# Graph attention and edge MLP messages over edges sorted by source

A Trainium2 kernel in raw Bass, and a series of changes to it. Each change is traced through the code, then its result is given.

The kernel pads 200000 edges to 196 groups of 1024 and sorts them by source node: one-hot matmuls count the edges and look up start positions, `rank` adds the place within a group, and indirect DMAs scatter the records to DRAM. Segment scans form attention weights over the sorted records, and a message stage takes 208 groups of four pairs of tiles through a gather, an edge product, a Relu and a one-hot sum into `agg`. The output stage multiplies by `w2` and adds the product to `x2`. Each stage is a block in which the sync, gpsimd, vector, scalar and tensor queues run on their own, with buffers mostly doubled and indexed by `par`, and counts on semaphores order their reuse. `pairs` keeps the first two groups outside its loop, so that `first` and `freed` can omit the waits that those groups do not need.

## The inputs

The reference program's inputs, by name, type and shape:

~~~text
x: float32 [6250, 128]
src: int32 [200000]
dst: int32 [200000]
edge_attr_64: float32 [200000, 64]
L0_gnn_W: float32 [128, 128]
L0_gnn_att: float32 [1, 4, 64]
L0_gnn_bias: float32 [128]
L1_gnn_W1: float32 [320, 256]
L1_gnn_b1: float32 [256]
L1_gnn_W2: float32 [256, 128]
L1_gnn_b2: float32 [128]
~~~

## The kernel

This version passes the check below. Parts that the changes do not touch are left out, as marked.

~~~python
from contextlib import ExitStack
import concourse.bass as bass
from concourse import mybir
F32 = mybir.dt.float32
BF16 = mybir.dt.bfloat16
I32 = mybir.dt.int32
ALU = mybir.AluOpType
ACT = mybir.ActivationFunctionType
X = mybir.AxisListType.X
P = 128
NODES, EDGES = 6250, 200000
D, HEADS, OC, ED, HID = 128, 4, 32, 64, 256
NB = -(-NODES // P)
NODES_P = NB * P
G = 8
GE = G * P
NG = -(-EDGES // GE)
EDGES_P = NG * GE
PAIR = 2 * P
NPAIR = (EDGES_P + NB * (PAIR - 1)) // PAIR
SLOTS = NPAIR * PAIR
TILES = SLOTS // P
NGS = TILES // G
EPS = 1e-5
SLOPE = 0.2
F_KEY, F_LOW, F_DST, F_SD, REC = ED, ED + 1, ED + 2, ED + 3, ED + 8
FILL = 26
HF = HEADS + 1
assert NPAIR % 4 == 0 and TILES % (2 * FILL) == 0 and NG % 2 == 0 and NGS % 2 == 0
def pairs(eng, body, n):
    body(0, 0)
    body(1, 1)
    with eng.Fori(1, n // 2) as i:
        body(i * 2, 0)
        body(i * 2 + 1, 1)
    if n % 2:
        body(n - 1, 0)
def first(k, n=1):
    return isinstance(k, int) and k < n
def freed(eng, sem, k, per=1):
    if not first(k, 2):
        eng.wait_ge(sem, (k - 1) * per)
# ... lines 43 to 49 left out
def row(ap, *dims):
    return ap.unsqueeze(1).to_broadcast(list(dims))
def col(ap, *dims):
    return ap.unsqueeze(len(dims) - 1).to_broadcast(list(dims))
def build(nc, x, src, dst, ea, W, att, bias, W1, b1, W2, b2, out):
    dram = lambda name, shape, dt: nc.dram_tensor(name, shape, dt).ap()
# ... lines 56 to 66 left out
    with ExitStack() as top:
        def sb(name, shape, dt, ctx=top):
            return ctx.enter_context(nc.sbuf_tensor(name, shape, dt))
        def pb(name, ctx, dt=F32):
            return ctx.enter_context(nc.psum_tensor(name, [P, 2048 // (4 if dt == F32 else 2)], dt))
        def sem(name):
            return top.enter_context(nc.semaphore(name))
# ... lines 74 to 85 left out
        def normed_product(block, ctx, tag, xs, wx, ncol, ready, evacuate, follow=None):
# ... lines 87 to 97 left out
            def _(v):
                link = Chain(v, s_ch)
                ready(v)
                link(v.tensor_reduce(st[:, 0, :], xs[:, :, :], X, ALU.add))
                link(v.tensor_scalar(st[:, 1, :], st[:, 0, :], 1.0 / D, None, ALU.mult))
                link(v.tensor_tensor(cent[:, :, :], xs[:, :, :], col(st[:, 1, :], P, NB, D), ALU.subtract))
                link(v.tensor_tensor(sq[:, :, :], cent[:, :, :], cent[:, :, :], ALU.mult))
                link(v.tensor_reduce(st[:, 2, :], sq[:, :, :], X, ALU.add))
                v.tensor_scalar(st[:, 3, :], st[:, 2, :], 1.0 / D, EPS, ALU.mult, ALU.add).then_inc(s_var, 1)
                v.wait_ge(s_std, 1)
                link(v.reciprocal(st[:, 1, :], st[:, 0, :]))
                def normed(b, par):
                    freed(v, s_t, b)
                    v.tensor_scalar(hb[:, par, :], cent[:, bass.ds(b, 1), :].rearrange("p o d -> p (o d)"),
                                    st[:, 1, bass.ds(b, 1)], 0.0, ALU.mult, ALU.max).then_inc(s_h, 1)
                    if follow and not first(b):
                        follow(v, b - 1, 1 - par, s_ev)
                pairs(v, normed, NB)
                if follow:
                    follow(v, NB - 1, (NB - 1) % 2, s_ev)
            @block.tensor
            def _(pe):
                ready(pe)
                def product(b, par):
                    pe.wait_ge(s_h, b + 1)
                    freed(pe, s_hT, b)
                    pe.transpose(tp[par][:, 0:P], hb[:, par, :], ident[:, :]).then_inc(s_t, 1)
                    pe.wait_ge(s_hT, b + 1)
                    freed(pe, s_ev, b)
                    pe.matmul(mp[par][:, 0:ncol], hT[:, par, :], wx[:, 0:ncol], start=True, stop=True).then_inc(s_mm, 1)
                pairs(pe, product, NB)
            @block.scalar
            def _(act):
                act.wait_ge(s_var, 1)
                act.activation(st[:, 0, :], st[:, 3, :], ACT.Sqrt).then_inc(s_std, 1)
                def moved(b, par):
                    act.wait_ge(s_t, b + 1)
                    freed(act, s_mm, b)
                    act.activation(hT[:, par, :], tp[par][:, 0:P], ACT.Copy).then_inc(s_hT, 1)
                    act.wait_ge(s_mm, b + 1)
                    evacuate(act, b, par, mp[par], s_ev)
                pairs(act, moved, NB)
        with ExitStack() as edges:
# ... lines 141 to 149 left out
            with ExitStack() as ctx:
# ... lines 151 to 166 left out
                def _(sp):
                    sp.dma_start(xs[:, :, :], x.rearrange("(b p) d -> p b d", p=P)).then_inc(s_in, 16)
                    sp.dma_start(wx[:, 0:D], W).then_inc(s_in, 16)
                    sp.dma_start(attb[:, :, :, :].rearrange("p h s c -> p (h s c)"),
                                 att.rearrange("o h c -> o (h c)").to_broadcast([P, 2 * HEADS * OC])).then_inc(s_in, 16)
                    sp.dma_start(ints[:, 0, :, :], src_v).then_inc(s_int, 16)
                    sp.dma_start(ints[:, 1, :, :], dst_v).then_inc(s_int, 16)
                    sp.wait_ge(s_pad, 2)
                    for k in range(8):
                        n = TILES * HF // 8
                        sp.dma_start(head_d[0:SLOTS, :].rearrange("(p c) f -> p (c f)", p=P)[:, k * n:(k + 1) * n],
                                     zero[:, :]).then_inc(s_fill, 16)
                    rows = rec_d.rearrange("(p k c) f -> k p (c f)", p=P, c=FILL)
                    with sp.Fori(0, TILES // FILL) as k:
                        sp.dma_start(rows[bass.ds(k, 1), :, :].rearrange("o p n -> (o p) n"),
                                     pad[:, :, :].rearrange("p c f -> p (c f)")).then_inc(s_fill, 16)
                    sp.wait_ge(s_low, 1)
                    sp.dma_start(low_src_v, low_src[:, :, :]).then_inc(s_lowst, 16)
                    sp.dma_start(low_dst_v, low_dst[:, :, :]).then_inc(s_lowst, 16)
                    sp.wait_ge(s_lowst, 32)
                    sp.wait_ge(s_fill, 16 * (8 + TILES // FILL))
                @block.gpsimd
                def _(pool):
                    pool.iota(iota_i[:, :], [[1, P]], base=0, channel_multiplier=0).then_inc(s_iota, 1)
                    pool.iota(part_i[:, :], [[0, 1]], base=0, channel_multiplier=1).then_inc(s_iota, 1)
                    pool.memset(ones[:, :], 1.0).then_inc(s_iota, 1)
                    pool.memset(pad[:, :, :], 0.0).then_inc(s_iota, 1)
                    pool.memset(zero[:, :], 0.0).then_inc(s_pad, 1)
                    pool.wait_ge(s_iota, 4)
                    pool.memset(pad[:, :, F_KEY:F_DST + 1], -1.0).then_inc(s_pad, 1)
                @block.vector
                def _(v):
# ... lines 199 to 205 left out
                    link(v.tensor_scalar(ident[:, :], iota[:, :], part[:, 0:1], None, ALU.is_equal))
                    v.wait_ge(s_in, 48)
                    for s in range(2):
                        v.tensor_tensor(wa[:, s, :, :], wx[:, 0:D].rearrange("p (h c) -> p h c", h=HEADS),
# ... lines 210 to 223 left out
                def ready(eng):
                    eng.wait_ge(s_wx, 1)
                    eng.wait_ge(s_in, 48)
                def evacuate(act, b, par, ps, moved):
                    if not first(b, 2):
# ... lines 229 to 238 left out
                def _(act):
                    act.wait_ge(s_hs[0], 16 * (NB - NB // 2))
                    act.wait_ge(s_hs[1], 16 * (NB // 2))
            with ExitStack() as ctx:
# ... lines 243 to 248 left out
                def _(v):
                    v.memset(cnt[:, :, :], 0.0).then_inc(s_cnt, 1)
                    def add(g, par):
                        v.wait_ge(s_hist, g + 1)
                        v.wait_ge(s_cnt, g + 1)
                        v.tensor_tensor(cnt[:, :, :].rearrange("p s a -> p (s a)"), cnt[:, :, :].rearrange("p s a -> p (s a)"),
                                        hist[par][:, 0:G * NB], ALU.add).then_inc(s_cnt, 1)
                    def onehot(g, par):
                        freed(v, s_hist, g)
                        v.tensor_tensor(oh_low[:, par, :, :], col(low_src[:, bass.ds(g, 1), :].rearrange("p o j -> p (o j)"), P, G, P),
                                        row(iota_b[:, :], P, G, P), ALU.is_equal)
                        v.tensor_tensor(oh_high[:, par, :, :], col(high_src[:, bass.ds(g, 1), :].rearrange("p o j -> p (o j)"), P, G, NB),
                                        row(iota_b[:, 0:NB], P, G, NB), ALU.is_equal).then_inc(s_oh, 1)
                        if not first(g):
                            add(g - 1, 1 - par)
                    pairs(v, onehot, NG)
                    add(NG - 1, (NG - 1) % 2)
                @block.tensor
                def _(pe):
                    def count(g, par):
                        pe.wait_ge(s_oh, g + 1)
                        if not first(g, 2):
                            pe.wait_ge(s_cnt, g)
                        for j in range(G):
                            mm = pe.matmul(hist[par][:, j * NB:(j + 1) * NB], oh_low[:, par, j, :], oh_high[:, par, j, :],
                                           start=True, stop=True)
                        mm.then_inc(s_hist, 1)
                    pairs(pe, count, NG)
            with ExitStack() as ctx:
# ... lines 278 to 288 left out
                @block.gpsimd
                def _(pool):
                    pool.iota(pair_i[:, :], [[1, NPAIR]], base=0, channel_multiplier=0).then_inc(s_pi, 1)
                @block.vector
                def _(v):
# ... lines 294 to 318 left out
                    v.wait_ge(s_pi, 1)
                    v.tensor_scalar(pair_f[:, :], pair_i[:, :], t[:, 0, 0:1], None, ALU.is_ge).then_inc(s_ge, 1)
                    v.wait_ge(s_bp, 1)
                    half = NPAIR // 2
# ... lines 323 to 325 left out
                def _(pe):
                    pe.wait_ge(s_deg, 1)
                    pe.matmul(sums[:, 0:NB], above[:, :], deg[:, :], start=True, stop=True).then_inc(s_sum, 1)
                    pe.matmul(sums[:, NB:2 * NB], ones[:, :], deg[:, :], start=True, stop=True).then_inc(s_sum, 1)
                    pe.wait_ge(s_ge, 1)
                    half = NPAIR // 2
                    for k in range(2):
                        mm = pe.matmul(bp[k][0:1, 0:half], ones[0:NB, 0:1], pair_f[0:NB, k * half:(k + 1) * half],
                                       start=True, stop=True)
                    mm.then_inc(s_bp, 1)
            with ExitStack() as ctx:
                oh_low = sb("c_oh_low", [P, 2, G, P], BF16, ctx)
                oh_high = sb("c_oh_high", [P, 2, G, NB], BF16, ctx)
                oh_dst = sb("c_oh_dst", [P, 2, G, NB], BF16, ctx)
                src_row = sb("src_row", [P, 2, P, G], I32, ctx)
                lsrc_row = sb("lsrc_row", [P, 2, P, G], BF16, ctx)
                ldst_row = sb("ldst_row", [P, 2, P, G], BF16, ctx)
                ohT_src = sb("ohT_src", [P, 2, P, G], F32, ctx)
                ohT_dst = sb("ohT_dst", [P, 2, P, G], F32, ctx)
                same = sb("same", [P, G, P], F32, ctx)
                rank = sb("rank", [P, 2, G], F32, ctx)
                pick = sb("pick", [P, G, NB], F32, ctx)
                picked = sb("picked", [P, G], F32, ctx)
                pick_sd = sb("pick_sd", [P, G, HEADS, NB], F32, ctx)
                place = sb("place", [P, 2, G], I32, ctx)
                rec = sb("rec", [P, 2, G, REC], F32, ctx)
                hist = [pb(f"c_hist{k}", ctx) for k in range(2)]
                pos_ps = [pb(f"pos_ps{k}", ctx) for k in range(2)]
                sd_ps = [pb(f"sd_ps{k}", ctx) for k in range(4)]
                s_ld = [sem(f"group_loaded{k}") for k in range(2)]
                s_sc = [sem(f"group_scattered{k}") for k in range(2)]
                s_z, s_oh, s_ohT, s_eq = sem("rec_zeroed"), sem("onehot_ready"), sem("onehotT_ready"), sem("rank_ready")
                s_hist, s_tab, s_pos, s_sd = sem("hist_ready"), sem("table_moved"), sem("start_looked_up"), sem("score_looked_up")
                s_pick, s_picked, s_picksd, s_rec = sem("start_masked"), sem("start_picked"), sem("score_masked"), sem("record_ready")
                s_heads, s_go = sem("heads_scattered"), sem("scatter_begun")
                s_lb = sem("load_begun")
                block = ctx.enter_context(nc.Block())
                @block.sync
                def _(sp):
                    def load(g, par):
                        if not first(g, 2):
                            sp.wait_ge(s_sc[par], (g - par) * (8 * G))
                            sp.sem_inc(s_lb, 1)
                            sp.wait_ge(s_eq, g - 1)
                        one = bass.ds(g, 1)
                        sp.dma_start(rec[:, par, :, 0:ED], ea_v[one, :, :, :].rearrange("o p j f -> (o p) j f")).then_inc(s_ld[par], 16)
                        for to, of in ((src_row, src), (lsrc_row, low_src_d), (ldst_row, low_dst_d)):
                            sp.dma_start(to[:, par, :, :].rearrange("p q j -> p (q j)"),
                                         of.rearrange("(g e) -> g e", e=GE)[one, :].to_broadcast([P, GE])).then_inc(s_ld[par], 16)
                    sp.wait_ge(s_z, 1)
                    pairs(sp, load, NG)
                @block.gpsimd
                def _(pool):
                    for a in range(NB):
                        pool.indirect_dma_start(head_d, bass.IndirectOffsetOnAxis(ap=head_i[:, a:a + 1], axis=0),
                                                head[:, a, :], None).then_inc(s_heads, 16)
                    def scatter(g, par):
                        pool.wait_ge(s_rec, g + 1)
                        pool.wait_ge(s_ld[par], (g - par) * 32 + 64)
                        pool.sem_inc(s_go, 1)
                        for j in range(G):
                            pool.indirect_dma_start(rec_d, bass.IndirectOffsetOnAxis(ap=place[:, par, j:j + 1], axis=0),
                                                    rec[:, par, j, :], None).then_inc(s_sc[par], 16)
                    pairs(pool, scatter, NG)
                    pool.wait_ge(s_heads, 16 * NB)
                    pool.wait_ge(s_sc[0], 8 * G * NG)
                    pool.wait_ge(s_sc[1], 8 * G * NG)
                @block.vector
                def _(v):
                    v.memset(rec[:, :, :, :], 0.0).then_inc(s_z, 1)
                    def prepare(g, par):
                        one = bass.ds(g, 1)
                        tile = lambda a: a[:, one, :].rearrange("p o j -> p (o j)")
                        freed(v, s_hist, g)
                        v.tensor_tensor(oh_low[:, par, :, :], col(tile(low_src), P, G, P), row(iota_b[:, :], P, G, P), ALU.is_equal)
                        v.tensor_tensor(oh_high[:, par, :, :], col(tile(high_src), P, G, NB), row(iota_b[:, 0:NB], P, G, NB),
                                        ALU.is_equal).then_inc(s_oh, 1)
                        v.wait_ge(s_ld[par], (g - par) * 32 + 64)
                        if not first(g, 2):
                            v.wait_ge(s_sd, (g - 1) * 4)
                        v.tensor_scalar(ohT_src[:, par, :, :], lsrc_row[:, par, :, :], part[:, 0:1], None, ALU.is_equal)
                        v.tensor_scalar(ohT_dst[:, par, :, :], ldst_row[:, par, :, :], part[:, 0:1], None,
                                        ALU.is_equal).then_inc(s_ohT, 1)
                        v.tensor_tensor(oh_dst[:, par, :, :], col(tile(high_dst), P, G, NB), row(iota_b[:, 0:NB], P, G, NB), ALU.is_equal)
                        if not first(g):
                            v.wait_ge(s_eq, g)
                        for j in range(G):
                            eq = v.scalar_tensor_tensor(out=same[:, j, :], in0=src_row[:, par, :, j],
                                                        scalar=src_f[:, one, j:j + 1].rearrange("p o j -> p (o j)"),
                                                        in1=below[:, :], op0=ALU.is_equal, op1=ALU.mult,
                                                        accum_out=rank[:, par, j:j + 1])
                        eq.then_inc(s_eq, 1)
                        if not first(g):
                            v.wait_ge(s_hist, g)
                            v.wait_ge(s_pos, g)
                            if not first(g, 2):
# ... lines 422 to 424 left out
                    def finish(g, par):
# ... lines 426 to 429 left out
                        v.tensor_tensor(pick[:, :, :], pos_ps[par][:, 0:G * NB].rearrange("p (j a) -> p j a", j=G),
                                        oh_high[:, par, :, :], ALU.mult).then_inc(s_pick, 1)
                        for q in range(4):
                            v.wait_ge(s_sd, g * 4 + (q + 1))
                            if q == 0 and not first(g):
                                v.wait_ge(s_rec, g)
                            for k in range(2):
                                ins = v.tensor_tensor(
                                    pick_sd[:, 2 * q + k, :, :],
                                    sd_ps[q][:, k * HEADS * NB:(k + 1) * HEADS * NB].rearrange("p (h a) -> p h a", h=HEADS),
                                    row(oh_dst[:, par, 2 * q + k, :], P, HEADS, NB), ALU.mult)
                            ins.then_inc(s_picksd, 1)
                        v.wait_ge(s_pick, g + 1)
                        v.tensor_reduce(picked[:, :], pick[:, :, :], X, ALU.add).then_inc(s_picked, 1)
                        v.wait_ge(s_picksd, g * 4 + 4)
                        v.tensor_reduce(rec[:, par, :, F_SD:F_SD + HEADS], pick_sd[:, :, :, :], X, ALU.add)
                        for f, of in ((F_KEY, src_f), (F_LOW, low_src), (F_DST, dst_f)):
                            v.tensor_copy(rec[:, par, :, f], of[:, one, :].rearrange("p o j -> p (o j)"))
                        v.wait_ge(s_picked, g + 1)
                        v.wait_ge(s_eq, g + 1)
                        v.tensor_tensor(place[:, par, :], picked[:, :], rank[:, par, :], ALU.add).then_inc(s_rec, 1)
                    v.wait_ge(s_z, 1)
                    prepare(0, 0)
                    prepare(1, 1)
                    finish(0, 0)
# ... lines 455 to 465 left out
                def _(pe):
                    def look_up(g, par):
# ... lines 468 to 473 left out
                        mm.then_inc(s_hist, 1)
                        pe.wait_ge(s_ohT, g + 1)
                        if not first(g):
                            pe.wait_ge(s_tab, g)
# ... lines 478 to 482 left out
                        for q in range(4):
                            if not first(g):
                                pe.wait_ge(s_picksd, (g - 1) * 4 + (q + 1))
                            for k in range(2):
                                mm = pe.matmul(sd_ps[q][:, k * HEADS * NB:(k + 1) * HEADS * NB], ohT_dst[:, par, :, 2 * q + k],
                                               tab_sd[:, :, :].rearrange("p h a -> p (h a)"), start=True, stop=True)
                            mm.then_inc(s_sd, 1)
                    pairs(pe, look_up, NG)
        with ExitStack() as soft:
            S = TILES
# ... lines 493 to 496 left out
            with ExitStack() as ctx:
# ... lines 498 to 513 left out
                NSCAN = 5
# ... lines 515 to 517 left out
                def _(sp):
                    sp.dma_start(fld[:, :, :], recs[:, :, F_KEY:F_SD + HEADS]).then_inc(s_in, 16)
                    sp.dma_start(hd[:, :, :], head_d[0:SLOTS, :].rearrange("(p c) f -> p c f", p=P)).then_inc(s_in, 16)
                    sp.wait_ge(s_e0, 1)
                    sp.dma_start(edge[1:P, 0:1], recs[0:P - 1, S - 1, F_KEY:F_KEY + 1],
                                 allow_slow_non_contiguous=True).then_inc(s_in, 16)
                    sp.dma_start(edge[0:P - 1, 1:2], recs[1:P, 0, F_KEY:F_KEY + 1],
                                 allow_slow_non_contiguous=True).then_inc(s_in, 16)
                    sp.wait_ge(s_lr, 1)
                    sp.dma_start(low_row_d.rearrange("(p c) -> p c", p=P), lowrow[:, :]).then_inc(s_ls, 16)
                    sp.wait_ge(s_ls, 16)
                @block.tensor
                def _(pe):
                    for k in range(NSCAN):
                        pe.wait_ge(s_endr, k + 1)
                        pe.transpose(tps[0][0:HF, 0:P], ends[:, 0, :], ident[:, :])
                        pe.transpose(tps[1][0:HF, 0:P], ends[:, 1, :], ident[:, :]).then_inc(s_endt, 1)
                        pe.wait_ge(s_carr, k + 1)
                        pe.transpose(tps[2][:, 0:HF], carT[:, 1:P + 1], ident[0:HF, 0:HF]).then_inc(s_cart, 1)
                @block.scalar
                def _(act):
                    for n in range(2):
                        act.wait_ge(s_mr, n + 1)
                        if n == 0:
                            e = act.activation(al[:, :, :], al[:, :, :], ACT.Exp)
                        else:
                            e = act.activation(sc[:, :, :], sc[:, :, :], ACT.Exp, scale=-1.0)
                        e.then_inc(s_exp, 1)
                @block.vector
                def _(v):
# ... lines 548 to 551 left out
                    v.wait_ge(s_e0, 1)
                    v.wait_ge(s_in, 64)
                    key = fld[:, :, 0]
                    v.tensor_tensor(fwd[:, 1:S], fld[:, 1:S, 0], fld[:, 0:S - 1, 0], ALU.is_equal)
# ... lines 556 to 560 left out
                    def segments(k, outs, datas, op, back):
# ... lines 562 to 574 left out
                        if back:
                            link(v.memset(carT[:, P:P + 1], 0.0))
                            v.tensor_tensor_scan(carT[:, 0:P][:, ::-1], endsT[:, 1, ::-1], endsT[:, 0, ::-1], 0.0,
                                                 ALU.mult, op).then_inc(s_carr, 1)
                        else:
                            link(v.memset(carT[:, 1:2], 0.0))
                            v.tensor_tensor_scan(carT[:, 2:P + 2], endsT[:, 1, :], endsT[:, 0, :], 0.0,
                                                 ALU.mult, op).then_inc(s_carr, 1)
                        v.wait_ge(s_cart, k + 1)
                        link(v.tensor_copy(car[:, :], tps[2][:, 0:HF]))
# ... lines 585 to 616 left out
            with ExitStack() as ctx:
# ... lines 618 to 625 left out
                def _(v):
                    def weigh(g, par):
                        tile = lambda a: a[:, bass.ds(g * G, G)]
                        freed(v, s_acc, g)
                        v.tensor_tensor(oh_high[:, par, :, :], col(tile(high_dst), P, G, NB), row(iota_b[:, 0:NB], P, G, NB),
                                        ALU.is_equal).then_inc(s_hi, 1)
                        v.tensor_tensor(oh_low[:, par, :, :], col(tile(low_dst), P, G, P), row(iota_b[:, :], P, G, P), ALU.is_equal)
                        v.wait_ge(s_hi, g + 1)
                        for h in range(HEADS):
                            ins = v.tensor_tensor(oh_w[:, par, :, h, :], oh_high[:, par, :, :],
                                                  col(al[:, h, bass.ds(g * G, G)], P, G, NB), ALU.mult)
                        ins.then_inc(s_w, 1)
                    pairs(v, weigh, NGS)
                    v.wait_ge(s_acc, NGS)
                    v.tensor_copy(wgt[:, :, :].rearrange("p h a -> p (h a)"), acc[:, 0:HEADS * NB]).then_inc(s_out, 1)
                @block.tensor
                def _(pe):
                    def gather(g, par):
                        pe.wait_ge(s_w, g + 1)
                        for j in range(G):
                            mm = pe.matmul(acc[:, 0:HEADS * NB], oh_low[:, par, j, :],
                                           oh_w[:, par, j, :, :].rearrange("p h a -> p (h a)"),
                                           start=first(g) and j == 0, stop=isinstance(g, int) and g == NGS - 1 and j == G - 1,
                                           skip_group_check=True)
                        mm.then_inc(s_acc, 1)
                    pairs(pe, gather, NGS)
        pn = sb("pn", [P, NB, 3, HID], BF16)
        with ExitStack() as ctx:
# ... lines 654 to 660 left out
            with ExitStack() as c2:
# ... lines 662 to 664 left out
                def _(sp):
                    sp.dma_start(x2[:, :, :], x.rearrange("(b p) d -> p b d", p=P)).then_inc(s_in, 16)
                    sp.dma_start(hh[:, :, :], h_d.rearrange("(b p) d -> p b d", p=P)).then_inc(s_in, 16)
                    sp.dma_start(bias_b[:, :], bias.rearrange("(o f) -> o f", o=1).to_broadcast([P, D])).then_inc(s_in, 16)
                    sp.dma_start(b1_b[:, :], b1.rearrange("(o f) -> o f", o=1).to_broadcast([P, HID])).then_inc(s_in, 16)
                    sp.dma_start(w1[:, :, :], W1[0:2 * D, :].rearrange("(s d) f -> d s f", s=2)).then_inc(s_in, 16)
                    sp.wait_ge(s_in, 80)
                @block.vector
                def _(v):
                    link = Chain(v, s_ch)
                    v.wait_ge(s_in, 80)
                    for h in range(HEADS):
                        sl = hh[:, :, h * OC:(h + 1) * OC]
                        ins = v.tensor_tensor(sl, sl, col(wgt[:, h, :], P, NB, OC), ALU.mult)
                    link(ins)
                    link(v.tensor_tensor(hh[:, :, :], hh[:, :, :], row(bias_b[:, :], P, NB, D), ALU.add))
                    v.tensor_tensor(x2[:, :, :], x2[:, :, :], hh[:, :, :], ALU.add).then_inc(s_x2, 1)
                    v.wait_ge(s_x2, 1)
# ... lines 683 to 687 left out
            def _(sp):
                sp.dma_start(x2_d.rearrange("(b p) d -> p b d", p=P), x2[:, :, :]).then_inc(s_xs, 16)
                sp.wait_ge(s_xs, 16)
# ... lines 691 to 712 left out
                v.wait_ge(s_pm, b + 1)
                v.tensor_copy(part3(2), p).then_inc(s_p3, 1)
            normed_product(block, ctx, "l1_", x2, w1f, 2 * HID, ready, evacuate, split)
            @block.scalar
            def _(act):
                act.wait_ge(s_qs[0], 16 * (NB - NB // 2))
                act.wait_ge(s_qs[1], 16 * (NB // 2))
        agg = sb("agg", [P, NB, HID], F32)
        with ExitStack() as ctx:
            PG, LAG = G // 2, 1
            w1c = sb("w1c", [ED, HID], F32, ctx)
            rec = sb("g_rec", [P, 2, G, REC], F32, ctx)
            lrow = sb("g_lrow", [P, 2, GE], BF16, ctx)
            ohT = sb("g_ohT", [P, 2, G // 2, P, 2], BF16, ctx)
            oh = sb("g_oh", [P, 2, G, P], F32, ctx)
            idx_f = sb("g_idx_f", [P, G], F32, ctx)
            idx = sb("g_idx", [P, 2, G], I32, ctx)
            qg = sb("g_q", [P, 2, G, HID], F32, ctx)
            eaT = sb("g_eaT", [ED, 2, G, P], F32, ctx)
            hid = sb("g_hid", [P, G, HID], F32, ctx)
            tp = [pb(f"g_tp{k}", ctx) for k in range(2)]
            hp = [pb(f"g_hp{k}", ctx) for k in range(4)]
            ap = [pb(f"g_ap{k}", ctx) for k in range(2)]
            s_w = sem("w1c_loaded")
            s_ld = [sem(f"g_loaded{k}") for k in range(2)]
            s_q = [sem(f"g_gathered{k}") for k in range(2)]
            s_if, s_idx, s_oh, s_az = sem("g_idx_f"), sem("g_idx_ready"), sem("g_onehot_ready"), sem("agg_zeroed")
            s_tp, s_eaT, s_hp, s_pre = sem("g_turned"), sem("g_eaT_ready"), sem("g_product"), sem("g_pre_ready")
            s_hid, s_ap, s_agg, s_go2 = sem("g_hidden_ready"), sem("g_pair_summed"), sem("g_added"), sem("gather_begun")
            s_tb, s_lb = sem("g_turn_begun"), sem("g_load_begun")
            block = ctx.enter_context(nc.Block())
            @block.sync
            def _(sp):
                sp.dma_start(w1c[:, :], W1[2 * D:2 * D + ED, :]).then_inc(s_w, 16)
                def load(g, par):
                    if not first(g, 2):
                        sp.wait_ge(s_oh, g - 1)
                        sp.sem_inc(s_lb, 1)
                        sp.wait_ge(s_tp, (g - 1) * 2)
                    one = bass.ds(g, 1)
                    sp.dma_start(rec[:, par, :, :].rearrange("p (u k) f -> p u (k f)", k=2),
                                 rec_d.rearrange("(g u p k) f -> g p u (k f)", p=P, k=2, u=PG)[one, :, :, :]
                                 .rearrange("o p u f -> (o p) u f")).then_inc(s_ld[par], 16)
                    sp.dma_start(lrow[:, par, :], low_row_d.rearrange("(g e) -> g e", e=GE)[one, :]
                                 .to_broadcast([P, GE])).then_inc(s_ld[par], 16)
                pairs(sp, load, NGS)
            @block.gpsimd
            def _(pool):
                def gather(g, par):
                    pool.wait_ge(s_idx, g + 1)
                    if not first(g, 2):
                        pool.wait_ge(s_hid, (g - 1) * G)
                    pool.sem_inc(s_go2, 1)
                    for j in range(G):
                        pool.indirect_dma_start(qg[:, par, j, :], None, q_d,
                                                bass.IndirectOffsetOnAxis(ap=idx[:, par, j:j + 1], axis=0)).then_inc(s_q[par], 16)
                pairs(pool, gather, NGS)
            @block.vector
            def _(v):
                v.memset(agg[:, :, :], 0.0).then_inc(s_az, 1)
                v.wait_ge(s_az, 1)
                def prepare(g, par):
                    v.wait_ge(s_ld[par], (g - par) * 16 + 32)
                    if not first(g):
                        v.wait_ge(s_idx, g)
                    v.tensor_scalar(idx_f[:, :], rec[:, par, :, F_DST], 0.0, None, ALU.max).then_inc(s_if, 1)
                    v.wait_ge(s_if, g + 1)
                    if not first(g, 2):
                        v.wait_ge(s_q[par], (g - par) * (8 * G))
                    v.tensor_copy(idx[:, par, :], idx_f[:, :]).then_inc(s_idx, 1)
                    if not first(g, 2):
                        v.wait_ge(s_hp, (g - 1) * G)
                        v.wait_ge(s_ap, (g - 1) * PG)
                    v.tensor_scalar(ohT[:, par, :, :, :].rearrange("p u q k -> p (u q k)"), lrow[:, par, :], part[:, 0:1], None, ALU.is_equal)
                    for j in range(G):
                        ins = v.tensor_scalar(oh[:, par, j, :], iota[:, :], rec[:, par, j, F_LOW:F_LOW + 1], None, ALU.is_equal)
                    ins.then_inc(s_oh, 1)
                def add(g, par, u):
                    if u == 0:
# ... lines 792 to 795 left out
                def collect(g, u):
                    b = v.value_load(blk[0:1, bass.ds(g * PG + u, 1)], min_val=0, max_val=NB - 1)
                    v.wait_ge(s_ap, g * PG + (u + 1))
                    if not (first(g) and u == 0):
                        v.wait_ge(s_agg, g * PG + u)
                    to = agg[:, bass.ds(b, 1), :].rearrange("p o f -> p (o f)")
                    v.tensor_tensor(to, to, ap[u % 2][:, 0:HID], ALU.add).then_inc(s_agg, 1)
                def group(g, par, last=False):
                    for u in range(PG):
                        add(g, par, u)
                        if u >= LAG + 1:
                            collect(g, u - LAG - 1)
                        elif not first(g):
                            collect(g - 1, PG + u - LAG - 1)
                        if u == 1 and not last:
                            prepare(g + 1, 1 - par)
# ... lines 812 to 822 left out
            def _(act):
                def turned(g, par):
                    for k in range(2):
                        act.wait_ge(s_tp, g * 2 + (k + 1))
                        if k == 0 and not first(g, 2):
                            act.wait_ge(s_hp, (g - 1) * G)
                        act.activation(eaT[:, par, 4 * k:4 * k + 4, :].rearrange("p j e -> p (j e)"),
                                       tp[k][0:ED, :], ACT.Copy).then_inc(s_eaT, 1)
                def group(g, par, last=False):
                    for j in range(G):
                        if j == 4 and not last:
                            turned(g + 1, 1 - par)
                        if not first(g):
                            act.wait_ge(s_ap, g * PG - PG + (j // 2 + 1))
                        act.wait_ge(s_pre, g * G + (j + 1))
                        act.activation(hid[:, j, :], qg[:, par, j, :], ACT.Relu).then_inc(s_hid, 1)
                turned(0, 0)
                group(0, 0)
                group(1, 1)
                with act.Fori(1, NGS // 2 - 1) as i:
                    group(i * 2, 0)
                    group(i * 2 + 1, 1)
                group(NGS - 2, 0)
                group(NGS - 1, 1, last=True)
            @block.tensor
            def _(pe):
                def turn(g, par):
                    pe.wait_ge(s_ld[par], (g - par) * 16 + 32)
                    for k in range(2):
                        if not first(g):
                            pe.wait_ge(s_eaT, g * 2 - 2 + (k + 1))
                        pe.sem_inc(s_tb, 1)
                        for j in range(4):
                            mm = pe.transpose(tp[k][0:ED, j * P:(j + 1) * P], rec[:, par, 4 * k + j, 0:ED], ident[:, :])
                        mm.then_inc(s_tp, 1)
                def hidden(g, par, u):
                    b = pe.value_load(blk[0:1, bass.ds(g * PG + u, 1)], min_val=0, max_val=NB - 1)
                    if u == 0:
                        pe.wait_ge(s_oh, g + 1)
                    if u % 2 == 0:
                        pe.wait_ge(s_eaT, g * 2 + (u // 2 + 1))
                    for k in range(2):
                        j = 2 * u + k
                        if not (first(g) and j < 4):
                            pe.wait_ge(s_pre, g * G + (j - 3) if j >= 3 else g * G - (3 - j))
                        to = hp[j % 4][:, 0:HID]
                        pe.matmul(to, eaT[:, par, j, :], w1c[:, :], start=True, stop=False)
                        for s in range(3):
                            mm = pe.matmul(to, ohT[:, par, u, :, k],
                                           pn[:, bass.ds(b, 1), s, :].rearrange("p o f -> p (o f)"),
                                           start=False, stop=(s == 2))
                        mm.then_inc(s_hp, 1)
                def summed(g, par, u):
                    if not (first(g) and u < 2):
                        pe.wait_ge(s_agg, g * PG + (u - 1) if u >= 1 else g * PG - 1)
                    for k in range(2):
                        j = 2 * u + k
                        pe.wait_ge(s_hid, g * G + (j + 1))
                        mm = pe.matmul(ap[u % 2][:, 0:HID], oh[:, par, j, :], hid[:, j, :], start=(k == 0), stop=(k == 1))
                    mm.then_inc(s_ap, 1)
                def group(g, par, last=False):
                    for u in range(PG):
                        hidden(g, par, u)
                        if u >= LAG:
                            summed(g, par, u - LAG)
                        elif not first(g):
                            summed(g - 1, 1 - par, PG + u - LAG)
                        if u == 2 and not last:
                            turn(g + 1, 1 - par)
                pe.wait_ge(s_w, 16)
                turn(0, 0)
                group(0, 0)
# ... lines 895 to 902 left out
        with ExitStack() as ctx:
# ... lines 904 to 915 left out
            def _(sp):
                sp.dma_start(x2[:, :, :], x2_d.rearrange("(b p) d -> p b d", p=P)).then_inc(s_in, 16)
                sp.dma_start(w2[:, :, :], W2.rearrange("(s p) d -> p s d", p=P)).then_inc(s_in, 16)
                sp.dma_start(b2_b[:, :], b2.rearrange("(o f) -> o f", o=1).to_broadcast([P, D])).then_inc(s_in, 16)
                sp.wait_ge(s_x, NB)
                sp.dma_start(out[0:full_b * P, :].rearrange("(b p) d -> p b d", p=P), x2[:, 0:full_b, :]).then_inc(s_o, 16)
                sp.dma_start(out[full_b * P:NODES, :], x2[0:NODES - full_b * P, full_b, :]).then_inc(s_o, 16)
                sp.wait_ge(s_o, 32)
            @block.vector
            def _(v):
                v.wait_ge(s_in, 48)
                def stage(b, par):
                    freed(v, s_tp, b)
                    v.tensor_copy(ab[:, par, :], agg[:, bass.ds(b, 1), :].rearrange("p o f -> p (o f)")).then_inc(s_b, 1)
                    xb = x2[:, bass.ds(b, 1), :].rearrange("p o d -> p (o d)")
                    v.scalar_tensor_tensor(out=xb, in0=b2_b[:, :], scalar=deg[:, bass.ds(b, 1)], in1=xb,
                                           op0=ALU.mult, op1=ALU.add).then_inc(s_d, 1)
                    v.wait_ge(s_op, b + 1)
                    v.wait_ge(s_d, b + 1)
                    v.tensor_tensor(xb, xb, op[par][:, 0:D], ALU.add).then_inc(s_x, 1)
                pairs(v, stage, NB)
            @block.scalar
            def _(act):
                def turned(b, par):
                    act.wait_ge(s_tp, b + 1)
                    freed(act, s_op, b)
                    act.activation(aT[:, par, :, :].rearrange("p s n -> p (s n)"), tp[par][:, 0:2 * P], ACT.Copy).then_inc(s_aT, 1)
                pairs(act, turned, NB)
            @block.tensor
            def _(pe):
                pe.wait_ge(s_in, 48)
                def product(b, par):
                    pe.wait_ge(s_b, b + 1)
                    freed(pe, s_aT, b)
                    for s in range(2):
                        mm = pe.transpose(tp[par][:, s * P:(s + 1) * P], ab[:, par, s * P:(s + 1) * P], ident[:, :])
                    mm.then_inc(s_tp, 1)
                    pe.wait_ge(s_aT, b + 1)
                    freed(pe, s_x, b)
                    for s in range(2):
                        mm = pe.matmul(op[par][:, 0:D], aT[:, par, s, :], w2[:, s, :], start=(s == 0), stop=(s == 1))
                    mm.then_inc(s_op, 1)
                pairs(pe, product, NB)
def kernel(x, src, dst, edge_attr_64, L0_gnn_W, L0_gnn_att, L0_gnn_bias, L1_gnn_W1, L1_gnn_b1, L1_gnn_W2, L1_gnn_b2):
# ... lines 960 to 972 left out
    args = [nc.dram_tensor(n, a.shape, mybir.dt.from_np(a.dtype), kind="ExternalInput").ap() for n, a in arrays.items()]
    out = nc.dram_tensor("out", (NODES, D), F32, kind="ExternalOutput").ap()
# ... lines 975 to 978 left out
~~~

## The check

Each version is built for the chip and then run in the instruction-level simulator with its race detector on. The run must end, and the outputs must be finite and agree with the reference within bounds. A version can fail by a data race (a PSUM bank conflict among them), a semaphore race, a deadlock, NaN or inf, wrong values, a read of memory that it has not written, or a refusal by the build. The simulator fills memory that was never written with NaN and refuses most reads of bytes that still belong to an earlier tile.

## Change 1, to the kernel above

~~~diff
--- before.py
+++ after.py
@@ -923,7 +923,7 @@
                 sp.wait_ge(s_o, 32)
             @block.vector
             def _(v):
-                v.wait_ge(s_in, 48)
+                v.wait_ge(s_in, 32)
                 def stage(b, par):
                     freed(v, s_tp, b)
                     v.tensor_copy(ab[:, par, :], agg[:, bass.ds(b, 1), :].rearrange("p o f -> p (o f)")).then_inc(s_b, 1)
@@ -943,7 +943,7 @@
                 pairs(act, turned, NB)
             @block.tensor
             def _(pe):
-                pe.wait_ge(s_in, 48)
+                pe.wait_ge(s_in, 32)
                 def product(b, par):
                     pe.wait_ge(s_b, b + 1)
                     freed(pe, s_aT, b)
~~~

The change lowers the wait on `s_in` in the output stage from 48 to 32 on the vector and tensor engines, while three loads still add 16 each. Two things are to be checked: whether `x2` and `b2_b` have fully landed before `stage` reads them, and whether `w2` has fully landed before the matmuls of `product` read it.

The sync queue loads `x2`, `w2` and `b2_b`, each with `.then_inc(s_in, 16)`, so all three have landed only at 48. The vector engine now goes on at 32. Its `stage(0, 0)` copies `agg`, then one `scalar_tensor_tensor` reads `b2_b[:, :]` and `xb`, a slice of `x2`.

The Trainium skill, on its page DMA: Bandwidth & Descriptors, says that a transfer's increments come from up to 16 engines that finish independently, and that transfers sharing a semaphore can fill each other's count. So 32 can be made by `x2` and `w2`, with `b2_b` still in flight, or by `w2` and `b2_b`, with `x2` still in flight. The wait does not tell these apart, which is a semaphore race.

`pe.wait_ge(s_in, 32)` has the same fault for `w2`. `product` also needs `s_b`, which the vector engine raises only after its own wait, so the vector engine's wait is the first on which a read depends.

Verdict: it fails with a semaphore race.

Result: the version failed with a semaphore race.

~~~text
SemaphoreRace: DVE (I-4730) waits for semaphore $199 o_inputs >= 32, which can be met by SP (I-4720) (incremented it to 16), SP (I-4721) (incremented it to 32) and also by SP (I-4721) (incremented it to 32), SP (I-4722) (incremented it to 48): on hardware the wait may pass after either.
~~~

## Change 2, to the kernel above

~~~diff
--- before.py
+++ after.py
@@ -358,22 +358,27 @@
                 s_hist, s_tab, s_pos, s_sd = sem("hist_ready"), sem("table_moved"), sem("start_looked_up"), sem("score_looked_up")
                 s_pick, s_picked, s_picksd, s_rec = sem("start_masked"), sem("start_picked"), sem("score_masked"), sem("record_ready")
                 s_heads, s_go = sem("heads_scattered"), sem("scatter_begun")
-                s_lb = sem("load_begun")
+                s_ea = [sem(f"attributes_loaded{k}") for k in range(2)]
                 block = ctx.enter_context(nc.Block())
                 @block.sync
                 def _(sp):
                     def load(g, par):
                         if not first(g, 2):
-                            sp.wait_ge(s_sc[par], (g - par) * (8 * G))
-                            sp.sem_inc(s_lb, 1)
                             sp.wait_ge(s_eq, g - 1)
                         one = bass.ds(g, 1)
-                        sp.dma_start(rec[:, par, :, 0:ED], ea_v[one, :, :, :].rearrange("o p j f -> (o p) j f")).then_inc(s_ld[par], 16)
                         for to, of in ((src_row, src), (lsrc_row, low_src_d), (ldst_row, low_dst_d)):
                             sp.dma_start(to[:, par, :, :].rearrange("p q j -> p (q j)"),
                                          of.rearrange("(g e) -> g e", e=GE)[one, :].to_broadcast([P, GE])).then_inc(s_ld[par], 16)
-                    sp.wait_ge(s_z, 1)
                     pairs(sp, load, NG)
+                @block.scalar
+                def _(act):
+                    def load(g, par):
+                        if not first(g, 2):
+                            act.wait_ge(s_sc[par], (g - par) * (8 * G))
+                        act.dma_start(rec[:, par, :, 0:ED], ea_v[bass.ds(g, 1), :, :, :].rearrange("o p j f -> (o p) j f")
+                                      ).then_inc(s_ea[par], 16)
+                    act.wait_ge(s_z, 1)
+                    pairs(act, load, NG)
                 @block.gpsimd
                 def _(pool):
                     for a in range(NB):
@@ -381,7 +386,7 @@
                                                 head[:, a, :], None).then_inc(s_heads, 16)
                     def scatter(g, par):
                         pool.wait_ge(s_rec, g + 1)
-                        pool.wait_ge(s_ld[par], (g - par) * 32 + 64)
+                        pool.wait_ge(s_ea[par], (g - par) * 8 + 16)
                         pool.sem_inc(s_go, 1)
                         for j in range(G):
                             pool.indirect_dma_start(rec_d, bass.IndirectOffsetOnAxis(ap=place[:, par, j:j + 1], axis=0),
@@ -400,7 +405,7 @@
                         v.tensor_tensor(oh_low[:, par, :, :], col(tile(low_src), P, G, P), row(iota_b[:, :], P, G, P), ALU.is_equal)
                         v.tensor_tensor(oh_high[:, par, :, :], col(tile(high_src), P, G, NB), row(iota_b[:, 0:NB], P, G, NB),
                                         ALU.is_equal).then_inc(s_oh, 1)
-                        v.wait_ge(s_ld[par], (g - par) * 32 + 64)
+                        v.wait_ge(s_ld[par], (g - par) * 24 + 48)
                         if not first(g, 2):
                             v.wait_ge(s_sd, (g - 1) * 4)
                         v.tensor_scalar(ohT_src[:, par, :, :], lsrc_row[:, par, :, :], part[:, 0:1], None, ALU.is_equal)
@@ -409,6 +414,7 @@
                         v.tensor_tensor(oh_dst[:, par, :, :], col(tile(high_dst), P, G, NB), row(iota_b[:, 0:NB], P, G, NB), ALU.is_equal)
                         if not first(g):
                             v.wait_ge(s_eq, g)
+                        freed(v, s_rec, g)
                         for j in range(G):
                             eq = v.scalar_tensor_tensor(out=same[:, j, :], in0=src_row[:, par, :, j],
                                                         scalar=src_f[:, one, j:j + 1].rearrange("p o j -> p (o j)"),
@@ -442,6 +448,8 @@
                         v.wait_ge(s_pick, g + 1)
                         v.tensor_reduce(picked[:, :], pick[:, :, :], X, ALU.add).then_inc(s_picked, 1)
                         v.wait_ge(s_picksd, g * 4 + 4)
+                        if not first(g, 2):
+                            v.wait_ge(s_sc[par], (g - par) * (8 * G))
                         v.tensor_reduce(rec[:, par, :, F_SD:F_SD + HEADS], pick_sd[:, :, :, :], X, ALU.add)
                         for f, of in ((F_KEY, src_f), (F_LOW, low_src), (F_DST, dst_f)):
                             v.tensor_copy(rec[:, par, :, f], of[:, one, :].rearrange("p o j -> p (o j)"))
~~~

The change moves the edge attribute load to the scalar queue with its own semaphore `s_ea`, and gives the vector engine waits on `s_rec` and `s_sc`. Two things are to be checked: whether `s_eq` alone keeps the sync queue from refilling `src_row`, `lsrc_row` and `ldst_row` before their last readers finish, and whether `rec`, `rank` and `place` are rewritten only after their earlier readers finish.

The sync queue's `load` issues three row transfers, 48 on `s_ld[par]`, and `prepare` waits for `(g - par) * 24 + 48`, the full count. The row readers are the two `ohT` ops and, behind them, eight `scalar_tensor_tensor` ops, the last of which raises `s_eq`. `sp.wait_ge(s_eq, g - 1)` so covers groups 0 to g - 2. The Trainium skill, on its page PSUM — Partial Sum Buffer, calls the vector queue strict FIFO, so the earlier row reads are covered too.

`scatter` adds 8 * 16 = 128 to `s_sc[par]`, and `(g - par) * (8 * G)` is that count through group g - 2. The scalar queue waits for it before it refills `rec[:, par, :, 0:ED]`; `finish` waits for it before it writes the other columns of `rec` and `place`. `scatter` waits for the full 16 per load on `s_ea[par]`. `rank` is read by the `place` op, which raises `s_rec`; `freed(v, s_rec, g)` requires g - 1, through group g - 2, before the `accum_out` writes.

Verdict: it passes the check.

Result: the version passed the check.

## Change 3, to the kernel above

This one passes the check and is taken as given; some later changes start from it.

~~~diff
--- before.py
+++ after.py
@@ -739,7 +739,7 @@
             s_if, s_idx, s_oh, s_az = sem("g_idx_f"), sem("g_idx_ready"), sem("g_onehot_ready"), sem("agg_zeroed")
             s_tp, s_eaT, s_hp, s_pre = sem("g_turned"), sem("g_eaT_ready"), sem("g_product"), sem("g_pre_ready")
             s_hid, s_ap, s_agg, s_go2 = sem("g_hidden_ready"), sem("g_pair_summed"), sem("g_added"), sem("gather_begun")
-            s_tb, s_lb = sem("g_turn_begun"), sem("g_load_begun")
+            s_tb = sem("g_turn_begun")
             block = ctx.enter_context(nc.Block())
             @block.sync
             def _(sp):
@@ -747,7 +747,6 @@
                 def load(g, par):
                     if not first(g, 2):
                         sp.wait_ge(s_oh, g - 1)
-                        sp.sem_inc(s_lb, 1)
                         sp.wait_ge(s_tp, (g - 1) * 2)
                     one = bass.ds(g, 1)
                     sp.dma_start(rec[:, par, :, :].rearrange("p (u k) f -> p u (k f)", k=2),
~~~

## Change 4, on top of change 2

This one passes the check and is taken as given; a later change starts from it.

~~~diff
--- before.py
+++ after.py
@@ -345,6 +345,8 @@
                 same = sb("same", [P, G, P], F32, ctx)
                 rank = sb("rank", [P, 2, G], F32, ctx)
                 pick = sb("pick", [P, G, NB], F32, ctx)
+                minus_part = sb("minus_part", [P, 1], F32, ctx)
+                one_col = sb("one_col", [P, 1], F32, ctx)
                 picked = sb("picked", [P, G], F32, ctx)
                 pick_sd = sb("pick_sd", [P, G, HEADS, NB], F32, ctx)
                 place = sb("place", [P, 2, G], I32, ctx)
@@ -354,6 +356,7 @@
                 sd_ps = [pb(f"sd_ps{k}", ctx) for k in range(4)]
                 s_ld = [sem(f"group_loaded{k}") for k in range(2)]
                 s_sc = [sem(f"group_scattered{k}") for k in range(2)]
+                s_away = sem("distances_ready")
                 s_z, s_oh, s_ohT, s_eq = sem("rec_zeroed"), sem("onehot_ready"), sem("onehotT_ready"), sem("rank_ready")
                 s_hist, s_tab, s_pos, s_sd = sem("hist_ready"), sem("table_moved"), sem("start_looked_up"), sem("score_looked_up")
                 s_pick, s_picked, s_picksd, s_rec = sem("start_masked"), sem("start_picked"), sem("score_masked"), sem("record_ready")
@@ -365,6 +368,7 @@
                     def load(g, par):
                         if not first(g, 2):
                             sp.wait_ge(s_eq, g - 1)
+                            sp.wait_ge(s_ohT, g - 1)
                         one = bass.ds(g, 1)
                         for to, of in ((src_row, src), (lsrc_row, low_src_d), (ldst_row, low_dst_d)):
                             sp.dma_start(to[:, par, :, :].rearrange("p q j -> p (q j)"),
@@ -372,7 +376,19 @@
                     pairs(sp, load, NG)
                 @block.scalar
                 def _(act):
+                    def turned_onehots(g, par):
+                        act.wait_ge(s_ld[par], (g - par) * 24 + 48)
+                        if not first(g, 2):
+                            act.wait_ge(s_sd, (g - 1) * 4)
+                        for oh, low in ((ohT_src, lsrc_row), (ohT_dst, ldst_row)):
+                            act.activation(oh[:, par, :, :], low[:, par, :, :], ACT.Abs, bias=minus_part[:, 0:1]
+                                           ).then_inc(s_away, 1)
+                        for k, oh in enumerate((ohT_src, ohT_dst)):
+                            act.wait_ge(s_away, g * 2 + (k + 1))
+                            ins = act.activation(oh[:, par, :, :], oh[:, par, :, :], ACT.Relu, bias=one_col[:, 0:1], scale=-1.0)
+                        ins.then_inc(s_ohT, 1)
                     def load(g, par):
+                        turned_onehots(g, par)
                         if not first(g, 2):
                             act.wait_ge(s_sc[par], (g - par) * (8 * G))
                         act.dma_start(rec[:, par, :, 0:ED], ea_v[bass.ds(g, 1), :, :, :].rearrange("o p j f -> (o p) j f")
@@ -397,6 +413,8 @@
                     pool.wait_ge(s_sc[1], 8 * G * NG)
                 @block.vector
                 def _(v):
+                    v.tensor_scalar(minus_part[:, :], part[:, 0:1], -1.0, None, ALU.mult)
+                    v.memset(one_col[:, :], 1.0)
                     v.memset(rec[:, :, :, :], 0.0).then_inc(s_z, 1)
                     def prepare(g, par):
                         one = bass.ds(g, 1)
@@ -406,11 +424,6 @@
                         v.tensor_tensor(oh_high[:, par, :, :], col(tile(high_src), P, G, NB), row(iota_b[:, 0:NB], P, G, NB),
                                         ALU.is_equal).then_inc(s_oh, 1)
                         v.wait_ge(s_ld[par], (g - par) * 24 + 48)
-                        if not first(g, 2):
-                            v.wait_ge(s_sd, (g - 1) * 4)
-                        v.tensor_scalar(ohT_src[:, par, :, :], lsrc_row[:, par, :, :], part[:, 0:1], None, ALU.is_equal)
-                        v.tensor_scalar(ohT_dst[:, par, :, :], ldst_row[:, par, :, :], part[:, 0:1], None,
-                                        ALU.is_equal).then_inc(s_ohT, 1)
                         v.tensor_tensor(oh_dst[:, par, :, :], col(tile(high_dst), P, G, NB), row(iota_b[:, 0:NB], P, G, NB), ALU.is_equal)
                         if not first(g):
                             v.wait_ge(s_eq, g)
@@ -727,7 +740,7 @@
                 act.wait_ge(s_qs[1], 16 * (NB // 2))
         agg = sb("agg", [P, NB, HID], F32)
         with ExitStack() as ctx:
-            PG, LAG = G // 2, 1
+            PG, LAG = G // 2, 2
             w1c = sb("w1c", [ED, HID], F32, ctx)
             rec = sb("g_rec", [P, 2, G, REC], F32, ctx)
             lrow = sb("g_lrow", [P, 2, GE], BF16, ctx)
@@ -863,8 +876,9 @@
                         for j in range(4):
                             mm = pe.transpose(tp[k][0:ED, j * P:(j + 1) * P], rec[:, par, 4 * k + j, 0:ED], ident[:, :])
                         mm.then_inc(s_tp, 1)
-                def hidden(g, par, u):
-                    b = pe.value_load(blk[0:1, bass.ds(g * PG + u, 1)], min_val=0, max_val=NB - 1)
+                def block_of(g, u):
+                    return pe.value_load(blk[0:1, bass.ds(g * PG + u, 1)], min_val=0, max_val=NB - 1)
+                def hidden(g, par, u, b):
                     if u == 0:
                         pe.wait_ge(s_oh, g + 1)
                     if u % 2 == 0:
@@ -889,8 +903,11 @@
                         mm = pe.matmul(ap[u % 2][:, 0:HID], oh[:, par, j, :], hid[:, j, :], start=(k == 0), stop=(k == 1))
                     mm.then_inc(s_ap, 1)
                 def group(g, par, last=False):
+                    b = block_of(g, 0)
                     for u in range(PG):
-                        hidden(g, par, u)
+                        hidden(g, par, u, b)
+                        if u < PG - 1:
+                            b = block_of(g, u + 1)
                         if u >= LAG:
                             summed(g, par, u - LAG)
                         elif not first(g):
~~~

## Change 5, on top of change 4

~~~diff
--- before.py
+++ after.py
@@ -876,9 +876,8 @@
                         for j in range(4):
                             mm = pe.transpose(tp[k][0:ED, j * P:(j + 1) * P], rec[:, par, 4 * k + j, 0:ED], ident[:, :])
                         mm.then_inc(s_tp, 1)
-                def block_of(g, u):
-                    return pe.value_load(blk[0:1, bass.ds(g * PG + u, 1)], min_val=0, max_val=NB - 1)
-                def hidden(g, par, u, b):
+                def hidden(g, par, u):
+                    b = pe.value_load(blk[0:1, bass.ds(g * PG + u, 1)], min_val=0, max_val=NB - 1)
                     if u == 0:
                         pe.wait_ge(s_oh, g + 1)
                     if u % 2 == 0:
@@ -903,11 +902,8 @@
                         mm = pe.matmul(ap[u % 2][:, 0:HID], oh[:, par, j, :], hid[:, j, :], start=(k == 0), stop=(k == 1))
                     mm.then_inc(s_ap, 1)
                 def group(g, par, last=False):
-                    b = block_of(g, 0)
                     for u in range(PG):
-                        hidden(g, par, u, b)
-                        if u < PG - 1:
-                            b = block_of(g, u + 1)
+                        hidden(g, par, u)
                         if u >= LAG:
                             summed(g, par, u - LAG)
                         elif not first(g):
~~~

The change drops `block_of` and reads the block number inside `hidden` again, with `LAG` left at 2. Two things are to be checked: whether `b` names the block of pair `g * PG + u` for every slice of `pn` that `hidden` reads, and whether the tensor engine's order of `hidden`, `summed` and `turn` lets every wait be met.

`hidden` opens with `b = pe.value_load(...)` at index `g * PG + u`, with the same `g` and `u` as the call. For each of two `k`, three matmuls read `pn[:, bass.ds(b, 1), s, :]`, six in all. The next `value_load` opens the next `hidden`, behind all six in the tensor queue, so every slice takes the block of its own pair.

In group g the tensor engine runs `hidden` of `u`, then `summed` two pairs back, and at `u == 2` also `turn(g + 1, 1 - par)`. For g above 0, `hidden` needs `s_oh` at g + 1, from `prepare(g, ...)` inside the vector engine's group g - 1, `s_eaT` up to 2g + 2, from `turned` inside the scalar engine's group g - 1, and `s_pre` through the pair two back. `summed` of pair n (n = 4g + u) needs `s_agg` at n - 1, and `collect` of pair n - 2 needs `s_ap` at n - 1, which `summed` of pair n - 2 raised, and `s_agg` at n - 2, from `collect` of pair n - 3. `turn` follows `summed(g, par, 0)`, which needs `s_hid` at 8g + 2, while the scalar engine has raised 8g + 4 before it waits in `turned`. Each wait is met by earlier work.

Verdict: it passes the check.

Result: the version passed the check.

## Change 6, on top of change 3

~~~diff
--- before.py
+++ after.py
@@ -747,6 +747,7 @@
                 def load(g, par):
                     if not first(g, 2):
                         sp.wait_ge(s_oh, g - 1)
+                        sp.sem_inc(s_lb, 1)
                         sp.wait_ge(s_tp, (g - 1) * 2)
                     one = bass.ds(g, 1)
                     sp.dma_start(rec[:, par, :, :].rearrange("p (u k) f -> p u (k f)", k=2),
@@ -829,7 +830,7 @@
                                        tp[k][0:ED, :], ACT.Copy).then_inc(s_eaT, 1)
                 def group(g, par, last=False):
                     for j in range(G):
-                        if j == 4 and not last:
+                        if j == 2 and not last:
                             turned(g + 1, 1 - par)
                         if not first(g):
                             act.wait_ge(s_ap, g * PG - PG + (j // 2 + 1))
~~~

The change puts back the increment of `s_lb` in the message stage's `load`, and moves the scalar engine's call of `turned` from `j == 4` to `j == 2`. Two things are to be checked: whether `s_lb` still names a usable semaphore at that line, and whether the tensor engine can reach `turn(g + 1, 1 - par)` with only the `s_hid` increments made before `j == 2`.

In the version it starts from, the edge placement stage still has `s_lb = sem("load_begun")`. That is a local of `build`, and `sem` enters the semaphore into `top`, so it is still open in the message stage. `sp.sem_inc(s_lb, 1)` raises it and holds back neither wait of `load`.

On the scalar engine `turned(0, 0)` comes first. In `group(0, 0)`, `j` of 0 and 1 bring `s_hid` to 2, and at `j == 2` the engine enters `turned(1, 1)`, whose first wait is for `s_tp` at 1 * 2 + 1 = 3. `turn(0, 0)` made 2; the third increment belongs to `turn(1, 1)`.

The tensor engine calls `turn(g + 1, 1 - par)` at the end of `u == 2`. With `LAG` 1, `summed(0, 0, 1)` stands before it, and its first matmul, `j` = 2, waits for `s_hid` at 3. The scalar engine raises that only after `turned(1, 1)` returns. `s_tp` stays at 2 and `s_hid` at 2, so each engine waits for the other: a deadlock.

Verdict: it deadlocks.

Result: the version deadlocked.

~~~text
DeadlockException: Deadlock detected!
simulate(): machine quiescent with 23 timeline(s) still parked — deadlock:
  core 0 I-2519: parked on SemWait { wait: SyncWait { sync_type: semaphore, id: 191, ant_name: Some("g_product"), wait_mode: sem_ge_imm, wait_value: Some(7), wait_reg: None }, receive_overhead_ns: 7 }
  core 0 I-2521: parked on DeviceAcquire { device: Engine { engine: DVE, component: WAIT_STAGE }, role: OTHER, parts: DeviceParts { mask: 65535, mode: 0 } }
  core 0 I-2523: parked on DeviceAcquire { device: Engine { engine: DVE, component: WAIT_STAGE }, role: OTHER, parts: DeviceParts { mask: 65535, mode: 0 } }
  core 0 I-3223: parked on SemWait { wait: SyncWait { sync_type: semaphore, id: 189, ant_name: Some("g_turned"), wait_mode: sem_ge_imm, wait_value: Some(3), wait_reg: None }, receive_overhead_ns: 8 }
[cut]
~~~

## Change 7, on top of change 3

~~~diff
--- before.py
+++ after.py
@@ -829,7 +829,7 @@
                                        tp[k][0:ED, :], ACT.Copy).then_inc(s_eaT, 1)
                 def group(g, par, last=False):
                     for j in range(G):
-                        if j == 4 and not last:
+                        if j == 2 and not last:
                             turned(g + 1, 1 - par)
                         if not first(g):
                             act.wait_ge(s_ap, g * PG - PG + (j // 2 + 1))
~~~

The change makes the scalar engine call `turned` for the next group at `j == 2` instead of `j == 4`. Two things are to be checked: whether `eaT[:, 1 - par]` is free of its matmul readers when `turned` rewrites it, and whether the `s_tp` increments that `turned` awaits can come before the scalar engine has produced `hid` for `j` of 2 and 3.

`eaT[:, par]` is read by the matmuls of `hidden`, which raise `s_hp` once per `j`, eight per group. `turned` waits at `k == 0` for `(g - 1) * G`, which covers groups 0 to g - 2, the earlier readers of that half; for group 1 half 1 has no earlier reader. The wait sits inside `turned`, so the half is free wherever the call stands.

In `group(0, 0)` the scalar engine raises `s_hid` to 2 with `j` of 0 and 1. At `j == 2` it enters `turned(1, 1)` and waits for `s_tp` at 3. `turn(0, 0)` has raised `s_tp` to 2, so the third increment has to come from `turn(1, 1)`.

The tensor engine at `u == 2` issues `hidden`, then `summed(g, par, u - LAG)`, which is `summed(0, 0, 1)`, and only then `turn`. That `summed` covers `j` of 2 and 3 and waits first for `s_hid` at 3. The scalar engine would raise 3 behind `turned(1, 1)`. Neither count moves from 2, the circle is closed, and the stage deadlocks in its first group.

Verdict: it deadlocks.

Result: the version deadlocked.

~~~text
DeadlockException: Deadlock detected!
simulate(): machine quiescent with 23 timeline(s) still parked — deadlock:
  core 0 I-2517: parked on SemWait { wait: SyncWait { sync_type: semaphore, id: 191, ant_name: Some("g_product"), wait_mode: sem_ge_imm, wait_value: Some(7), wait_reg: None }, receive_overhead_ns: 7 }
  core 0 I-2519: parked on DeviceAcquire { device: Engine { engine: DVE, component: WAIT_STAGE }, role: OTHER, parts: DeviceParts { mask: 65535, mode: 0 } }
  core 0 I-2521: parked on DeviceAcquire { device: Engine { engine: DVE, component: WAIT_STAGE }, role: OTHER, parts: DeviceParts { mask: 65535, mode: 0 } }
  core 0 I-3221: parked on SemWait { wait: SyncWait { sync_type: semaphore, id: 189, ant_name: Some("g_turned"), wait_mode: sem_ge_imm, wait_value: Some(3), wait_reg: None }, receive_overhead_ns: 8 }
[cut]
~~~
